# A change to a kernel

A Trainium2 kernel in raw Bass. Each change is traced through the code before it is run; then its result is given, and at the end why.

## The inputs

The reference program's inputs, by name, type and shape:

~~~text
L0_attn_X: float32 [2, 1024, 256]
L0_attn_ln_g: float32 [256]
L0_attn_ln_b: float32 [256]
L0_attn_Wq: float32 [256, 256]
L0_attn_bq: float32 [256]
L0_attn_Wk: float32 [256, 256]
L0_attn_bk: float32 [256]
L0_attn_Wv: float32 [256, 256]
L0_attn_bv: float32 [256]
L0_attn_Wo: float32 [256, 256]
L0_attn_bo: float32 [256]
L0_ffn_U: float32 [8, 256, 64]
L0_ffn_V: float32 [8, 64, 256]
L0_ffn_W1: float32 [256, 256]
L0_ffn_b1: float32 [256]
L0_ffn_W2: float32 [256, 8]
L0_ffn_b2: float32 [8]
~~~

## The kernel

This version passes the check below.

~~~python
from contextlib import ExitStack
import concourse.bass as bass
from concourse import mybir
ALU = mybir.AluOpType
ACT = mybir.ActivationFunctionType
AX = mybir.AxisListType
F32 = mybir.dt.float32
F32R = mybir.dt.float32r
BF16 = mybir.dt.bfloat16
I32 = mybir.dt.int32
P = 128
HEADS = 16
DH = 16
HPG = 4
VW = 32
CHUNK = 512
TPC = CHUNK // P
LN_EPS = 1e-5
MASKED = -1e30
RSQRT_MAGIC = float(0x5F3759DF)
RING = 3
STACKS = 3
PROBS = 3
ROWS = 2 * 3 * DH
def max_units(tiles):
    units = []
    for t in range(tiles):
        for k0 in range(0, (t + 1) * P, CHUNK):
            w = min(CHUNK, (t + 1) * P - k0)
            n = 4 if w == P else 2 if w == 2 * P else 1
            units += [(t, k0, w, tuple(range(j, j + n)), k0 + w == (t + 1) * P) for j in range(0, HPG, n)]
    return units
def score_steps(tiles):
    return [(c, kt, max(kt * P, c * CHUNK), kt == TPC * (c + 1) - 1)
            for c in range(tiles // TPC) for kt in range(TPC * (c + 1))]
def attention_order(b, groups, tiles, beside):
    units, steps = max_units(tiles), score_steps(tiles)
    U, ST = len(units), len(steps)
    per_chunk = [sum(u[0] // TPC == c for u in units) for c in range(tiles // TPC)]
    starts = [s for s in range(ST) if s == 0 or steps[s][0] != steps[s - 1][0]]
    order, issued, due = [], 0, []
    def issue_max(upto):
        nonlocal issued
        if issued == groups * U and due:
            order.append(("rows", b, *due.pop(0)[1:]))
        while issued < min(upto, groups * U):
            g, u = divmod(issued, U)
            order.append(("max", b, g, u))
            issued += 1
            c = units[u][0] // TPC
            if u == U - 1 or units[u + 1][0] // TPC != c:
                order.append(("split", b, g, c))
                due.append((issued + 3, g, c))
            while due and issued >= due[0][0]:
                order.append(("rows", b, *due.pop(0)[1:]))
    def target(k):
        first, second = per_chunk[0] + 6, U + 8
        if k < starts[1]:
            return first + (second - first) * k / starts[1]
        return second + (groups * U - second) * (k - starts[1]) / ((groups - 1) * ST - 3)
    issue_max(per_chunk[0] + 6)
    opening, order = order, []
    for k in range(groups * ST + 1):
        g, s = divmod(k, ST)
        for j in range(HPG):
            if k < groups * ST:
                if j == 0 and s in starts:
                    c = steps[s][0]
                    issue_max(g * U + sum(per_chunk[:c + 1]))
                    while due and (due[0][1], due[0][2]) <= (g, c):
                        order.append(("rows", b, *due.pop(0)[1:]))
                order.append(("score", b, g, s, j))
            issue_max(int(target(k + (j + 1) / HPG)))
            if j == 0 and k >= 2 and steps[(k - 2) % ST][3]:
                order.append(("drain", b, (k - 2) // ST, steps[(k - 2) % ST][0]))
            if j == 1 and k >= 3 and steps[(k - 3) % ST][3]:
                order.append(("turn", b, (k - 3) // ST, steps[(k - 3) % ST][0]))
        if k:
            order.append(("value", b, *divmod(k - 1, ST)))
        order += beside.get(k, [])
    return opening, order + [("drain", b, groups - 1, steps[-1][0]), ("turn", b, groups - 1, steps[-1][0])]
def woven(*lists):
    at = sorted(((i + 0.5) / len(l), n, i) for n, l in enumerate(lists) for i in range(len(l)))
    return [lists[n][i] for _, n, i in at]
def program_order(batches, groups, tiles, parts):
    C = tiles // TPC
    ks, pairs = range(parts), range(0, tiles, 2)
    def chunk_tiles(c):
        return range(c * TPC, (c + 1) * TPC)
    def begin(b, c):
        return ([("xt", b, c, k) for k in ks] + [("qk", b, m, c, w) for m in ks for w in range(2)]
                + [("stack", b, 0, c)])
    def residual(b, c):
        return [("ot", b, c, k) for k in ks] + [
            ("r1", b, t) for t in pairs if t in chunk_tiles(c)] + [("ln2", b, c * TPC, TPC)]
    def mixture(b, c):
        return ([("x1t", b, c, k) for k in ks], [("h", b, c, k) for k in ks] + [("lg", b, c), ("weigh", b, c)])
    def maps(b, c):
        ts = chunk_tiles(c)
        o = [[("vx", b, t)] * (t in ts) + [("avt", b, t - 1)] * (t - 1 in ts) + [("u", b, t - 2)] * (t - 2 in ts)
             for t in range(ts[0], ts[-1] + 3)]
        return [e for part in o for e in part]
    ST = len(score_steps(tiles))
    last = (groups - 1) * ST
    half = len(pairs) // 2
    vs = [[("v", b, t) for t in pairs] for b in range(batches)]
    third = [[("ln3", b, c * TPC, TPC) for c in range(C)] for b in range(batches)]
    order = [("load", 0)] + [("ln1", 0, c * TPC, TPC) for c in range(C)]
    for b in range(batches):
        res = [residual(b, c) for c in range(C)]
        mix = [mixture(b, c) for c in range(C)]
        m = [maps(b, c) for c in range(C)]
        beside = {last + 6: res[0], last + 10: mix[0][0], last + 11: mix[0][1][:parts]}
        for g in range(STACKS, groups):
            beside[(g - STACKS + 1) * ST] = [("stack", b, g, c) for c in range(C)]
        for i in range(2):
            beside[i] = vs[b][half + i:half + i + 1]
        if b:
            before = maps(b - 1, 1)
            beside[0] += before[9:] + third[b - 1][1:]
        opening, rest = attention_order(b, groups, tiles, beside)
        stacks = [("stack", b, g, c) for g in range(1, STACKS) for c in range(C)]
        if b == 0:
            order += begin(b, 0) + begin(b, 1) + woven(vs[0][:half], opening) + stacks
        else:
            order += third[b - 1][:1] + begin(b, 1) + before[:3] + woven(before[3:9], opening, vs[b][:half]) + stacks
        order += rest[:-1] + mix[0][1][parts:] + res[1][:0]
        order += rest[-1:] + [("alpha", b, 0)] + m[0][:2] + res[1][:parts] + m[0][2:6]
        (r4, r6, n) = res[1][parts:]
        order += [r4, m[0][6], r6, n] + m[0][7:10]
        turned, mixed = mix[1]
        if b + 1 < batches:
            nb = b + 1
            bc = begin(nb, 0)
            order += [("load", nb)] + m[0][10:11] + turned + m[0][11:] + mixed[:parts] + [("ln1", nb, 0, TPC)] + mixed[parts:]
            order += [("alpha", b, 1)] + bc[:parts] + [("ln1", nb, TPC, TPC)] + bc[parts:]
        else:
            order += m[0][10:11] + turned + m[0][11:] + mixed
            order += [("alpha", b, 1)] + m[1][:2] + third[b][:1] + m[1][2:-3] + [("ln3", b, TPC, 2)] + m[1][-3:] + [("ln3", b, TPC + 2, 2)]
    return order
def block_kernel(nc, x, vecs, rows, wq, wk, wv, wo, w1, w2, vt, ut, out):
    NB, S, D = x.shape
    T = S // P
    C = S // CHUNK
    KC = D // P
    E = w2.shape[1]
    ER = vt.shape[1]
    RC = ER // P
    G = HEADS // HPG
    PAIRS = HPG // 2
    units, steps = max_units(T), score_steps(T)
    U, ST = len(units), len(steps)
    order = program_order(NB, G, T, KC)
    x_v = x.rearrange("b (t p) d -> b p t d", p=P)
    out_v = out.rearrange("b (t p) d -> b p t d", p=P)
    with ExitStack() as ctx:
        def sb(name, shape, dt=F32):
            return ctx.enter_context(nc.sbuf_tensor(name, shape, dt))
        def sem(name):
            return ctx.enter_context(nc.semaphore(name))
        w_qk = sb("w_qk", [P, KC, 2, D])
        w_v = sb("w_v", [P, KC, D])
        w_o = sb("w_o", [P, KC, D])
        w_1 = sb("w_1", [P, KC, D])
        w_2 = sb("w_2", [P, KC, E])
        v_t = sb("v_t", [P, KC, ER])
        u_t = sb("u_t", [P, RC, D])
        cols = sb("cols", [P, 5, KC])
        flat = sb("flat", [P, 2 * D + E])
        ident = sb("ident", [P, P])
        ident_b = sb("ident_b", [P, P], BF16)
        mask = sb("mask", [P, P], BF16)
        x_in = sb("x_in", [P, T, D])
        x1 = sb("x1", [P, T, D])
        qk = sb("qk", [P, 2, 2, C, KC, CHUNK])
        va = sb("va", [P, T, HEADS, VW])
        stq = [sb(f"stq{i}", [P, C, HPG, CHUNK], F32R) for i in range(STACKS)]
        stk = [sb(f"stk{i}", [P, C, PAIRS, CHUNK], F32R) for i in range(STACKS)]
        pr = [sb(f"pr{i}", [P, HPG, CHUNK]) for i in range(PROBS)]
        mx = sb("mx", [P, 2, 2, HPG, TPC])
        mhl = sb("mhl", [P, 2, 2, HPG, TPC], F32R)
        mrow = sb("mrow", [2 * HPG * TPC, 2, P], F32R)
        av_raw = sb("av_raw", [P, 2, CHUNK])
        rs = sb("rs", [P, TPC, HPG])
        st6 = sb("st6", [P, T, 6])
        mv = sb("mv", [P, T, 2])
        nv = sb("nv", [P, 4, TPC])
        rstd = sb("rstd", [P, T])
        lg = sb("lg", [P, C, TPC, E])
        le = sb("le", [P, C, TPC, E])
        sm = sb("sm", [P, C, TPC])
        alpha = sb("alpha", [P, C, TPC, E])
        o_t = h_t = sb("o_t", [P, KC, CHUNK])
        x1_t = sb("x1_t", [P, KC, CHUNK])
        avx = sb("avx", [P, 2, ER])
        avt = sb("avt", [P, 2, ER])
        o_sb = y = x1
        xh = pr[0][:].rearrange("p h (t d) -> p (h t) d", d=D)
        xt = pr[2][:].rearrange("p (c k) s -> p c k s", c=C)
        ps = ctx.enter_context(nc.psum_tensor("ps", [P, 8, CHUNK], F32))
        values_bank, turn_bank = ps[:, 6, :], ps[:, 7, :]
        s_cols = sem("s_cols")
        s_flat = sem("s_flat")
        s_w = {n: sem(f"s_w_{n}") for n in ("qk", "v", "o", "1", "2", "vt", "ut")}
        s_x = [sem(f"s_x{i}") for i in range(T // 2)]
        s_ident = sem("s_ident")
        s_mask = sem("s_mask")
        s_stack_init = sem("s_stack_init")
        s_minus = sem("s_minus")
        s_ones = sem("s_ones")
        s_bo = sem("s_bo")
        s_dve = sem("s_dve")
        s_xh = sem("s_xh")
        s_act_full = sem("s_act_full")
        s_act_free = sem("s_act_free")
        s_dve_full = sem("s_dve_full")
        s_dve_free = sem("s_dve_free")
        s_high = sem("s_high")
        s_stack = [[sem(f"s_stack{i}_{c}") for c in range(C)] for i in range(STACKS)]
        s_split = sem("s_split")
        s_turned = sem("s_turned")
        s_turn_free = sem("s_turn_free")
        s_rows = [sem(f"s_rows{i}") for i in range(2)]
        s_causal = sem("s_causal")
        s_value = sem("s_value")
        s_drain = sem("s_drain")
        s_x1 = sem("s_x1_done")
        s_logits = sem("s_logits")
        s_weighed = sem("s_weighed")
        s_y = sem("s_y")
        s_out = sem("s_out")
        def count(*kinds):
            return {ev: n + 1 for n, ev in enumerate(e for e in order if e[0] in kinds)}
        n_act = count("xt", "score", "ot", "x1t", "h", "avt")
        n_dve = count("qk", "v", "max", "r1", "lg", "vx", "u")
        n_high = count("qk")
        n_ln1, n_ln2, n_ln3, n_weigh = count("ln1"), count("ln2"), count("ln3"), count("weigh")
        n_logits = count("lg")
        n_split, n_rows = count("split"), count("rows")
        n_turn = count("rows", "turn")
        n_value, n_drain = count("value"), count("drain")
        on_diagonal = [s for s, (c, kt, q0, _) in enumerate(steps) if q0 == kt * P]
        n_causal = {ev: n + 1 for n, ev in enumerate(e for e in order if e[0] == "value" and e[3] in on_diagonal)}
        LOADS = 16 * 6
        def act_bank(ev):
            return ps[:, RING + (n_act[ev] - 1) % RING, :]
        def dve_bank(ev):
            return ps[:, (n_dve[ev] - 1) % RING, :]
        def probs(b, g, s):
            return pr[(n_value["value", b, g, s] - 1) % PROBS]
        def stored(b):
            return sum(ev[1] < b for ev in n_ln3)
        def stack_of(b, g):
            return (b * G + g) % STACKS
        def last_step(c):
            return [s for s in range(ST) if steps[s][0] == c][-1]
        def span(c):
            return slice(c * CHUNK, (c + 1) * CHUNK)
        def tile(t):
            return slice(t * P, (t + 1) * P)
        block = ctx.enter_context(nc.Block())
        @block.sync
        def _(sp):
            def weight(dst, src, name):
                sp.dma_start(dst, src.rearrange("(k p) n -> p k n", p=P)).then_inc(s_w[name], 16)
            for ev in order:
                kind, b = ev[:2]
                if kind == "load":
                    for i in range(T // 2):
                        if b and i == 0:
                            sp.wait_ge(s_x1, n_ln2["ln2", b - 1, (C - 1) * TPC, TPC])
                        sp.dma_start(x_in[:, 2 * i:2 * i + 2, :], x_v[b, :, 2 * i:2 * i + 2, :]).then_inc(s_x[i], 16)
                        if b == 0 and i == 1:
                            sp.dma_start(cols[:], vecs.rearrange("p (v k) -> p v k", v=5)).then_inc(s_cols, 16)
                            weight(w_qk[:, :, 0, :], wq, "qk")
                            weight(w_qk[:, :, 1, :], wk, "qk")
                    if b == 0:
                        sp.dma_start(flat[:], rows.partition_broadcast(P)).then_inc(s_flat, 16)
                        weight(w_v[:], wv, "v")
                if kind == "stack":
                    _, _, g, c = ev
                    sp.wait_ge(s_dve_free, n_dve["qk", b, KC - 1, c, 1])
                    n = b * G + g
                    if n < STACKS:
                        sp.wait_ge(s_stack_init, n + 1)
                    else:
                        sp.wait_ge(s_value, n_value["value", *divmod(n - STACKS, G), ST - 1])
                    q, k = stq[stack_of(b, g)], stk[stack_of(b, g)]
                    two, one = slice(0, ROWS * 2 // 3), slice(ROWS * 2 // 3, ROWS)
                    heads = slice(2 * g * DH, 2 * (g + 1) * DH)
                    loads = [(k[two, c], qk[heads, 1, :, c]), (k[one, c], qk[heads, 1, 0, c])]
                    for i in range(2):
                        head = slice((2 * g + i) * DH, (2 * g + i + 1) * DH)
                        high = qk[head, 0, 0, c].rearrange("p m s -> p (m s)").unsqueeze(1)
                        loads += [(q[2 * i * DH:2 * (i + 1) * DH, c, 2 * i:2 * i + 2], high.to_broadcast([DH, 2, KC * CHUNK])),
                                  (q[one.start + i * DH:one.start + (i + 1) * DH, c, 2 * i:2 * i + 2], qk[head, 0, 1, c])]
                    for dst, src in loads:
                        sp.dma_start(dst.bitcast(F32), src).then_inc(s_stack[stack_of(b, g)][c], 16)
                    if n == 0 and c == C - 1:
                        weight(w_o[:], wo, "o")
                        weight(w_1[:], w1, "1")
                        weight(w_2[:], w2, "2")
                        weight(v_t[:], vt, "vt")
                        weight(u_t[:], ut, "ut")
                if kind == "rows":
                    _, _, g, c = ev
                    sp.wait_ge(s_turn_free, n_turn[ev])
                    sp.dma_start(stq[stack_of(b, g)][ROWS:ROWS + 2, c].bitcast(F32),
                                 mrow[:, c, :].bitcast(F32)).then_inc(s_rows[c], 16)
                if kind == "ln3":
                    _, _, t, n = ev
                    sp.wait_ge(s_y, n_ln3[ev])
                    sp.dma_start(out_v[b, :, t:t + n, :], y[:, t:t + n, :]).then_inc(s_out, 16)
            sp.wait_ge(s_out, 16 * stored(NB))
        @block.gpsimd
        def _(pool):
            pool.memset(ident[:], 0.0).then_inc(s_ident, 1)
            pool.memset(stq[0][0:ROWS].bitcast(F32), 0.0).then_inc(s_stack_init, 1)
            pool.wait_ge(s_ident, 1)
            pool.affine_select(out=ident[:], in_=ident[:], compare_op=ALU.not_equal, fill=1.0, base=0,
                               pattern=[[-1, P]], channel_multiplier=1).then_inc(s_ident, 1)
            pool.memset(ident_b[:], 0.0).then_inc(s_mask, 1)
            pool.memset(mask[:], 0.0).then_inc(s_mask, 1)
            pool.wait_ge(s_mask, 2)
            pool.affine_select(out=ident_b[:], in_=ident_b[:], compare_op=ALU.not_equal, fill=1.0, base=0,
                               pattern=[[-1, P]], channel_multiplier=1).then_inc(s_mask, 1)
            pool.affine_select(out=mask[:], in_=mask[:], compare_op=ALU.is_ge, fill=MASKED, base=0,
                               pattern=[[-1, P]], channel_multiplier=1).then_inc(s_mask, 1)
            pool.memset(va[:, :, :, DH:], 1.0).then_inc(s_ones, 1)
            for i in range(1, STACKS):
                pool.memset(stq[i][0:ROWS].bitcast(F32), 0.0).then_inc(s_stack_init, 1)
            pool.wait_ge(s_stack_init, STACKS)
            for i in range(STACKS):
                pool.memset(stk[i][ROWS:ROWS + 2].bitcast(F32), -1.0).then_inc(s_minus, 1)
                pool.wait_ge(s_minus, i + 1)
            for ev in order:
                kind, b = ev[:2]
                if kind == "ln1":
                    pool.wait_ge(s_flat, 16)
                    pool.wait_ge(s_xh, n_ln1[ev])
                    for t in range(ev[2], ev[2] + ev[3]):
                        pool.tensor_tensor(x_in[:, t, :], x_in[:, t, :], flat[:, D:2 * D], ALU.add).then_inc(s_bo, 1)
                if kind == "value" and ev in n_causal:
                    _, _, g, s = ev
                    q0 = steps[s][2]
                    blk = probs(b, g, s)[:, :, q0 % CHUNK:q0 % CHUNK + P]
                    pool.wait_ge(s_act_free, n_act["score", b, g, s, HPG - 1])
                    pool.affine_select(out=blk, in_=blk, compare_op=ALU.is_ge, fill=0.0, base=0,
                                       pattern=[[0, HPG], [1, P]], channel_multiplier=-1).then_inc(s_causal, 1)
        @block.scalar
        def _(act):
            act.wait_ge(s_cols, 16)
            for ev in order:
                kind, b = ev[:2]
                if kind in ("xt", "ot", "x1t", "h"):
                    _, _, c, k = ev
                    act.wait_ge(s_act_full, n_act[ev])
                    if kind == "xt":
                        ins = nc.scalar.activation(xt[:, c, k, :], act_bank(ev), ACT.Identity,
                                                   scale=cols[:, 0, k:k + 1], bias=cols[:, 1, k:k + 1])
                    elif kind == "h":
                        ins = nc.scalar.activation(h_t[:, k, :], act_bank(ev), ACT.Relu, bias=cols[:, 4, k:k + 1])
                    else:
                        ins = nc.scalar.activation((o_t if kind == "ot" else x1_t)[:, k, :], act_bank(ev), ACT.Copy)
                    ins.then_inc(s_act_free, 1)
                if kind == "qk":
                    _, _, m, c, w = ev
                    act.wait_ge(s_dve_full, n_dve[ev])
                    nc.scalar.activation(qk[:, w, 0, c, m].bitcast(F32R), dve_bank(ev),
                                         ACT.Identity, bias=cols[:, 2 + w, m:m + 1]).then_inc(s_high, 1)
                if kind == "score":
                    _, _, g, s, j = ev
                    c, kt, q0, _ = steps[s]
                    n = n_value["value", b, g, s]
                    if j == 0 and n > PROBS:
                        act.wait_ge(s_value, n - PROBS)
                    act.wait_ge(s_act_full, n_act[ev])
                    nc.scalar.activation(probs(b, g, s)[:, j, q0 - c * CHUNK:], act_bank(ev)[:, q0 - c * CHUNK:],
                                         ACT.Exp, scale=DH ** -0.5).then_inc(s_act_free, 1)
                if kind == "drain":
                    _, _, g, c = ev
                    act.wait_ge(s_value, n_value["value", b, g, last_step(c)])
                    n = n_drain[ev]
                    if n > 2:
                        before = [e for e in order if e[0] == "drain"][n - 3]
                        act.wait_ge(s_turned, n_turn["turn", *before[1:]])
                    nc.scalar.activation(av_raw[:, n % 2, :], values_bank, ACT.Copy).then_inc(s_drain, 1)
                if kind == "weigh":
                    c = ev[2]
                    act.wait_ge(s_logits, n_logits["lg", b, c])
                    nc.scalar.activation(le[:, c], lg[:, c], ACT.Exp).then_inc(s_weighed, 1)
                if kind == "avt":
                    t = ev[2]
                    act.wait_ge(s_act_full, n_act[ev])
                    if t >= 2:
                        act.wait_ge(s_dve_full, n_dve["u", b, t - 2])
                    nc.scalar.activation(avt[:, t % 2, :], act_bank(ev), ACT.Copy).then_inc(s_act_free, 1)
        @block.vector
        def _(dve):
            done = [0]
            def link(ins):
                done[0] += 1
                ins.then_inc(s_dve, 1)
                dve.wait_ge(s_dve, done[0])
            def make_rstd(ts):
                v, i, yy, t = (nv[:, n, :len(ts)] for n in range(4))
                span_ = slice(ts[0], ts[-1] + 1)
                link(nc.vector.tensor_scalar(v, mv[:, span_, 1], LN_EPS, None, ALU.add))
                link(nc.vector.tensor_scalar(i.bitcast(I32), v.bitcast(I32), 1, None, ALU.logical_shift_right))
                link(nc.vector.tensor_scalar(yy.bitcast(I32), i.bitcast(I32), -1.0, RSQRT_MAGIC, ALU.mult, ALU.add))
                for step in range(3):
                    link(nc.vector.tensor_tensor(t, yy, yy, ALU.mult))
                    link(nc.vector.scalar_tensor_tensor(i, t, -0.5, v, ALU.mult, ALU.mult))
                    dst = rstd[:, span_] if step == 2 else yy
                    link(nc.vector.scalar_tensor_tensor(dst, i, 1.5, yy, ALU.add, ALU.mult))
            def layer_norm(ts, dst, src, sem_):
                for t in ts:
                    ins = nc.vector.bn_stats(st6[:, t, :], src[:, t, :])
                link(ins)
                for t in ts:
                    ins = nc.vector.bn_aggr(mv[:, t, :], st6[:, t, :])
                link(ins)
                make_rstd(ts)
                for t in ts:
                    ins = nc.vector.tensor_scalar(dst[:, t, :], src[:, t, :], mv[:, t, 0:1], rstd[:, t:t + 1],
                                                  ALU.subtract, ALU.mult)
                ins.then_inc(sem_, 1)
            for ev in order:
                kind, b = ev[:2]
                if kind == "ln1":
                    _, _, t, n = ev
                    for i in range(t // 2, (t + n) // 2):
                        dve.wait_ge(s_x[i], 16 * (b + 1))
                    layer_norm(range(t, t + n), xh, x_in, s_xh)
                if kind == "qk":
                    _, _, m, c, w = ev
                    if n_high[ev] == 1:
                        dve.wait_ge(s_cols, 16)
                        dve.wait_ge(s_flat, 16)
                    dve.wait_ge(s_high, n_high[ev])
                    nc.vector.scalar_tensor_tensor(
                        qk[:, w, 1, c, m].bitcast(F32R), dve_bank(ev), cols[:, 2 + w, m:m + 1],
                        qk[:, w, 0, c, m], ALU.add, ALU.subtract).then_inc(s_dve_free, 1)
                if kind == "v":
                    t = ev[2]
                    dve.wait_ge(s_dve_full, n_dve[ev])
                    nc.vector.tensor_tensor(
                        va[:, t:t + 2, :, 0:DH],
                        dve_bank(ev).rearrange("p (t h d) -> p t h d", t=2, h=HEADS),
                        flat[:, 0:D].rearrange("p (h d) -> p h d", h=HEADS).unsqueeze(1).to_broadcast([P, 2, HEADS, DH]),
                        ALU.add).then_inc(s_dve_free, 1)
                if kind == "max":
                    _, _, g, u = ev
                    t, k0, w, heads, _ = units[u]
                    dve.wait_ge(s_dve_full, n_dve[ev])
                    dst = mx[:, t // TPC, k0 // CHUNK, heads[0]:heads[-1] + 1, t % TPC]
                    src = dve_bank(ev)[:, 0:len(heads) * w].rearrange("p (h k) -> p h k", k=w)
                    nc.vector.tensor_reduce(dst, src, AX.X, ALU.max).then_inc(s_dve_free, 1)
                    last_max = n_dve[ev]
                if kind == "split":
                    _, _, g, c = ev
                    dve.wait_ge(s_dve_free, last_max)
                    whole = mx[:, c, 0]
                    if c:
                        link(nc.vector.tensor_tensor(whole, mx[:, c, 0], mx[:, c, 1], ALU.max))
                    if n_split[ev] > 2:
                        dve.wait_ge(s_turned, n_turn["rows", *divmod(b * G + g - 1, G), c])
                    link(nc.vector.tensor_copy(mhl[:, c, 0], whole))
                    nc.vector.tensor_tensor(mhl[:, c, 1], whole, mhl[:, c, 0].bitcast(F32),
                                            ALU.subtract).then_inc(s_split, 1)
                if kind == "rows":
                    _, _, g, c = ev
                    dve.wait_ge(s_turned, n_turn[ev])
                    if b * G + g:
                        dve.wait_ge(s_rows[c], 16 * (b * G + g))
                    nc.vector.tensor_copy(mrow[:, c, :], turn_bank[0:2 * HPG * TPC, 0:P]).then_inc(s_turn_free, 1)
                if kind == "turn":
                    _, _, g, c = ev
                    dve.wait_ge(s_turned, n_turn[ev])
                    if b and g == 0 and c == 0:
                        dve.wait_ge(s_out, 16 * stored(b))
                    o4 = turn_bank.rearrange("p (t h v) -> p t h v", t=TPC, h=HPG)
                    link(nc.vector.reciprocal(rs[:], o4[:, :, :, DH]))
                    nc.vector.tensor_tensor(
                        o_sb[:, c * TPC:(c + 1) * TPC, g * HPG * DH:(g + 1) * HPG * DH].rearrange(
                            "p t (h d) -> p t h d", h=HPG),
                        o4[:, :, :, 0:DH], rs[:].unsqueeze(3).to_broadcast([P, TPC, HPG, DH]),
                        ALU.mult).then_inc(s_turn_free, 1)
                if kind == "r1":
                    t = ev[2]
                    dve.wait_ge(s_dve_full, n_dve[ev])
                    dve.wait_ge(s_bo, b * T + t + 2)
                    nc.vector.tensor_tensor(x_in[:, t:t + 2, :], dve_bank(ev).rearrange("p (t d) -> p t d", t=2),
                                            x_in[:, t:t + 2, :], ALU.add).then_inc(s_dve_free, 1)
                    dve.wait_ge(s_dve_free, n_dve[ev])
                if kind == "ln2":
                    layer_norm(range(ev[2], ev[2] + ev[3]), x1, x_in, s_x1)
                if kind == "lg":
                    c = ev[2]
                    dve.wait_ge(s_dve_full, n_dve[ev])
                    b2 = flat[:, 2 * D:].unsqueeze(1).to_broadcast([P, TPC, E])
                    nc.vector.tensor_tensor(lg[:, c], dve_bank(ev)[:, 0:TPC * E].rearrange("p (t e) -> p t e", t=TPC), b2,
                                            ALU.add).then_inc(s_dve_free, 1)
                    dve.wait_ge(s_dve_free, n_dve[ev])
                    link(nc.vector.tensor_reduce(sm[:, c], lg[:, c], AX.X, ALU.max))
                    nc.vector.tensor_tensor(lg[:, c], lg[:, c], sm[:, c].unsqueeze(2).to_broadcast([P, TPC, E]),
                                            ALU.subtract).then_inc(s_logits, 1)
                if kind == "alpha":
                    c = ev[2]
                    dve.wait_ge(s_weighed, n_weigh["weigh", b, c])
                    link(nc.vector.tensor_reduce(sm[:, c], le[:, c], AX.X, ALU.add))
                    link(nc.vector.reciprocal(sm[:, c], sm[:, c]))
                    link(nc.vector.tensor_tensor(alpha[:, c], le[:, c], sm[:, c].unsqueeze(2).to_broadcast([P, TPC, E]),
                                                 ALU.mult))
                if kind == "vx":
                    t = ev[2]
                    dve.wait_ge(s_dve_full, n_dve[ev])
                    if t >= 2:
                        dve.wait_ge(s_act_full, n_act["avt", b, t - 2])
                    nc.vector.tensor_tensor(
                        avx[:, t % 2, :].rearrange("p (e r) -> p e r", e=E),
                        dve_bank(ev).rearrange("p (e r) -> p e r", e=E),
                        alpha[:, t // TPC, t % TPC, :].unsqueeze(2).to_broadcast([P, E, ER // E]),
                        ALU.mult).then_inc(s_dve_free, 1)
                if kind == "u":
                    t = ev[2]
                    dve.wait_ge(s_dve_full, n_dve[ev])
                    nc.vector.tensor_tensor(x1[:, t, :], dve_bank(ev)[:, 0:D], x1[:, t, :], ALU.add).then_inc(s_dve_free, 1)
                if kind == "ln3":
                    dve.wait_ge(s_dve_free, n_dve["u", b, ev[2] + ev[3] - 1])
                    layer_norm(range(ev[2], ev[2] + ev[3]), y, x1, s_y)
        @block.tensor
        def _(pe):
            def take_act(ev):
                if n_act[ev] > RING:
                    pe.wait_ge(s_act_free, n_act[ev] - RING)
                return act_bank(ev)
            def take_dve(ev):
                if n_dve[ev] > RING:
                    pe.wait_ge(s_dve_free, n_dve[ev] - RING)
                return dve_bank(ev)
            def take_turn(ev):
                if n_turn[ev] > 1:
                    pe.wait_ge(s_turn_free, n_turn[ev] - 1)
            def weights(name, b, n=16):
                if b == 0:
                    pe.wait_ge(s_w[name], n)
            def turn(bank, src, c, k):
                for i in range(TPC):
                    last = nc.tensor.transpose(bank[:, tile(i)], src[:, c * TPC + i, tile(k)], ident[:])
                return last
            def product(out_, lhs, rhs, n):
                for k in range(n):
                    last = nc.tensor.matmul(out_, lhs(k), rhs(k), start=(k == 0), stop=(k == n - 1))
                return last
            pe.wait_ge(s_ident, 2)
            for ev in order:
                kind, b = ev[:2]
                if kind in ("xt", "ot", "x1t"):
                    _, _, c, k = ev
                    bank = take_act(ev)
                    if kind == "xt":
                        pe.wait_ge(s_xh, n_ln1["ln1", b, c * TPC, TPC])
                        src = xh
                    if kind == "ot":
                        pe.wait_ge(s_turn_free, n_turn["turn", b, G - 1, c])
                        src = o_sb
                    if kind == "x1t":
                        pe.wait_ge(s_x1, n_ln2["ln2", b, c * TPC, TPC])
                        src = x1
                    turn(bank, src, c, k).then_inc(s_act_full, 1)
                if kind == "qk":
                    _, _, m, c, w = ev
                    bank = take_dve(ev)
                    weights("qk", b, 32)
                    pe.wait_ge(s_act_free, n_act["xt", b, c, KC - 1])
                    product(bank, lambda k: w_qk[:, k, w, tile(m)], lambda k: xt[:, c, k, :], KC).then_inc(s_dve_full, 1)
                if kind == "v":
                    t = ev[2]
                    bank = take_dve(ev)
                    weights("v", b)
                    for i in range(2):
                        c, n = divmod(t + i, TPC)
                        last = product(bank[:, i * D:(i + 1) * D], lambda k: xt[:, c, k, tile(n)], lambda k: w_v[:, k, :], KC)
                    last.then_inc(s_dve_full, 1)
                if kind == "max":
                    _, _, g, u = ev
                    t, k0, w, heads, diagonal = units[u]
                    q, k = stq[stack_of(b, g)], stk[stack_of(b, g)]
                    if t % TPC == 0 and k0 == 0 and heads[0] == 0:
                        pe.wait_ge(s_stack[stack_of(b, g)][t // TPC], LOADS * ((b * G + g) // STACKS + 1))
                        if b == 0 and g == 0:
                            pe.wait_ge(s_mask, 4)
                    bank = take_dve(ev)
                    for i, j in enumerate(heads):
                        last = nc.tensor.matmul(bank[:, i * w:(i + 1) * w], q[0:ROWS, t // TPC, j, tile(t % TPC)],
                                                k[0:ROWS, k0 // CHUNK, j % 2, 0:w], start=True, stop=not diagonal)
                        if diagonal:
                            last = nc.tensor.matmul(bank[:, (i + 1) * w - P:(i + 1) * w], ident_b[:], mask[:],
                                                    start=False, stop=True)
                    last.then_inc(s_dve_full, 1)
                if kind == "rows":
                    _, _, g, c = ev
                    pe.wait_ge(s_split, n_split["split", b, g, c])
                    take_turn(ev)
                    nc.tensor.transpose(turn_bank[0:2 * HPG * TPC, 0:P],
                                        mhl[:, c].rearrange("p a h t -> p (a h t)").bitcast(F32),
                                        ident[:]).then_inc(s_turned, 1)
                if kind == "score":
                    _, _, g, s, j = ev
                    c, kt, q0, _ = steps[s]
                    if kt == 0 and j == 0:
                        if b == g == c == 0:
                            pe.wait_ge(s_minus, STACKS)
                        pe.wait_ge(s_rows[c], 16 * (b * G + g + 1))
                    bank = take_act(ev)
                    nc.tensor.matmul(bank[:, q0 - c * CHUNK:], stk[stack_of(b, g)][0:ROWS + 2, kt // TPC, j % 2, tile(kt % TPC)],
                                     stq[stack_of(b, g)][0:ROWS + 2, c, j, q0 - c * CHUNK:],
                                     start=True, stop=True).then_inc(s_act_full, 1)
                if kind == "value":
                    _, _, g, s = ev
                    c, kt, q0, ends = steps[s]
                    if ev in n_causal:
                        pe.wait_ge(s_causal, n_causal[ev])
                    else:
                        pe.wait_ge(s_act_free, n_act["score", b, g, s, HPG - 1])
                    if n_value[ev] == 1:
                        pe.wait_ge(s_ones, 1)
                    if g == 0:
                        pe.wait_ge(s_dve_free, n_dve["v", b, kt // 2 * 2])
                    if kt == 0:
                        if n_drain["drain", b, g, c] > 1:
                            pe.wait_ge(s_drain, n_drain["drain", b, g, c] - 1)
                    for j in range(HPG):
                        last = nc.tensor.matmul(values_bank[j * VW:(j + 1) * VW, q0 - c * CHUNK:],
                                                va[:, kt, g * HPG + j, :], probs(b, g, s)[:, j, q0 - c * CHUNK:],
                                                start=(kt == 0), stop=ends)
                    last.then_inc(s_value, 1)
                if kind == "turn":
                    _, _, g, c = ev
                    n = n_drain["drain", b, g, c]
                    pe.wait_ge(s_drain, n)
                    take_turn(ev)
                    for i in range(TPC):
                        last = nc.tensor.transpose(turn_bank[:, tile(i)], av_raw[:, n % 2, tile(i)], ident[:])
                    last.then_inc(s_turned, 1)
                if kind == "r1":
                    t = ev[2]
                    bank = take_dve(ev)
                    weights("o", b)
                    pe.wait_ge(s_act_free, n_act["ot", b, t // TPC, KC - 1])
                    for i in range(2):
                        last = product(bank[:, i * D:(i + 1) * D], lambda k: o_t[:, k, tile((t + i) % TPC)], lambda k: w_o[:, k, :], KC)
                    last.then_inc(s_dve_full, 1)
                if kind == "h":
                    _, _, c, m = ev
                    bank = take_act(ev)
                    weights("1", b)
                    pe.wait_ge(s_act_free, n_act["x1t", b, c, KC - 1])
                    product(bank, lambda k: w_1[:, k, tile(m)], lambda k: x1_t[:, k, :], KC).then_inc(s_act_full, 1)
                if kind == "lg":
                    c = ev[2]
                    bank = take_dve(ev)
                    weights("2", b)
                    pe.wait_ge(s_act_free, n_act["h", b, c, KC - 1])
                    for i in range(TPC):
                        last = product(bank[:, i * E:(i + 1) * E], lambda k: h_t[:, k, tile(i)],
                                       lambda k: w_2[:, k, :], KC)
                    last.then_inc(s_dve_full, 1)
                if kind == "vx":
                    t = ev[2]
                    bank = take_dve(ev)
                    weights("vt", b)
                    product(bank, lambda k: x1_t[:, k, tile(t % TPC)], lambda k: v_t[:, k, :], KC).then_inc(s_dve_full, 1)
                if kind == "avt":
                    t = ev[2]
                    bank = take_act(ev)
                    pe.wait_ge(s_dve_free, n_dve["vx", b, t])
                    for r in range(RC):
                        last = nc.tensor.transpose(bank[:, tile(r)], avx[:, t % 2, tile(r)], ident[:])
                    last.then_inc(s_act_full, 1)
                if kind == "u":
                    t = ev[2]
                    bank = take_dve(ev)
                    weights("ut", b)
                    pe.wait_ge(s_act_free, n_act["avt", b, t])
                    product(bank[:, 0:D], lambda k: avt[:, t % 2, tile(k)], lambda k: u_t[:, k, :], RC).then_inc(s_dve_full, 1)
def kernel(**inputs):
    import numpy as np
    import concourse.bacc as bacc
    from concourse.bass_utils import run_bass_kernel_spmd
    a = {k: np.asarray(v) for k, v in inputs.items()}
    x = a["L0_attn_X"]
    D = x.shape[-1]
    n = D // P
    def by_pairs(v):
        return v.reshape(-1, HEADS // HPG, 2, n, DH).transpose(0, 3, 1, 2, 4).reshape(v.shape)
    def by_partition(v):
        return v.reshape(n, P).T
    vecs = np.concatenate([by_partition(v) for v in (
        a["L0_attn_ln_g"], a["L0_attn_ln_b"], by_pairs(a["L0_attn_bq"]), by_pairs(a["L0_attn_bk"]), a["L0_ffn_b1"])], axis=1)
    rows = np.concatenate([a["L0_attn_bv"], a["L0_attn_bo"], a["L0_ffn_b2"]])
    ins = {
        "x": x, "vecs": vecs, "rows": rows,
        "wq": by_pairs(a["L0_attn_Wq"]), "wk": by_pairs(a["L0_attn_Wk"]), "wv": a["L0_attn_Wv"], "wo": a["L0_attn_Wo"],
        "w1": a["L0_ffn_W1"], "w2": a["L0_ffn_W2"],
        "vt": a["L0_ffn_V"].transpose(2, 0, 1).reshape(D, -1),
        "ut": a["L0_ffn_U"].transpose(0, 2, 1).reshape(-1, D),
    }
    nc = bacc.Bacc("TRN2", target_bir_lowering=False, num_devices=1)
    arrays, args = {}, []
    for name, v in ins.items():
        v = np.ascontiguousarray(v)
        arrays[f"in_{name}"] = v
        args.append(nc.dram_tensor(f"in_{name}", v.shape, mybir.dt.from_np(v.dtype), kind="ExternalInput").ap())
    out = nc.dram_tensor("out_y", x.shape, mybir.dt.from_np(x.dtype), kind="ExternalOutput").ap()
    block_kernel(nc, *args, out)
    r = run_bass_kernel_spmd(nc, [arrays], core_ids=[0])
    return r.results[0]["out_y"]
~~~

## The check

Each version is built for the chip and then run in the instruction-level simulator with its race detector on. The run must end, and the outputs must be finite and agree with the reference within bounds. A version can fail by a data race, a semaphore race, a deadlock, NaN or inf, wrong values, a read of memory that it has not written, or a refusal by the build. The simulator fills memory that was never written with NaN and refuses most reads of bytes that still belong to an earlier tile. The race detector takes semaphore waits and drains, with what follows from them, as order. Queue order serves between TensorE's matmuls and transposes, except in the row-tile case below; on another engine it does not order a compute instruction's write after an earlier compute instruction's read, whatever the distance. It also counts as data races, when nothing orders them, two engines on one PSUM bank and 32-partition quadrant, reads included; two matmuls from different row tiles of one tiling mode into one bank and quadrant; and two Pool instructions in which different Q7 cores both read or both write the same 16 partitions, the cores being counted from each operand's start partition. A wait on an engine's compute instruction covers its earlier compute instructions. Most reads of SBUF or PSUM bytes last written under another tensor's name are refused, padding included.

## Change 1, to the kernel above

~~~diff
--- before.py
+++ after.py
@@ -34,51 +34,57 @@
     return [(c, kt, max(kt * P, c * CHUNK), kt == TPC * (c + 1) - 1)
             for c in range(tiles // TPC) for kt in range(TPC * (c + 1))]
 def attention_order(b, groups, tiles, beside):
+    chunks = tiles // TPC
     units, steps = max_units(tiles), score_steps(tiles)
-    U, ST = len(units), len(steps)
-    per_chunk = [sum(u[0] // TPC == c for u in units) for c in range(tiles // TPC)]
-    starts = [s for s in range(ST) if s == 0 or steps[s][0] != steps[s - 1][0]]
+    blocks = [(i - c, c) for i in range(groups + chunks - 1) for c in range(chunks) if 0 <= i - c < groups]
+    todo = [(g, u) for g, c in blocks for u, unit in enumerate(units) if unit[0] // TPC == c]
+    at = [(g, s) for g, c in blocks for s, step in enumerate(steps) if step[0] == c]
+    first_step = [at.index((g, min(s for s, step in enumerate(steps) if step[0] == c))) for g, c in blocks]
+    needed = [sum(units[u][0] // TPC == c for u in range(len(units))) for _, c in blocks]
+    needed = [sum(needed[:i + 1]) for i in range(len(blocks))]
+    course = [(0, needed[0] + 6), (first_step[2], needed[2] + 3), (first_step[-1] - 3, needed[-1])]
     order, issued, due = [], 0, []
     def issue_max(upto):
         nonlocal issued
-        if issued == groups * U and due:
+        if issued == len(todo) and due:
             order.append(("rows", b, *due.pop(0)[1:]))
-        while issued < min(upto, groups * U):
-            g, u = divmod(issued, U)
+        while issued < min(upto, len(todo)):
+            g, u = todo[issued]
             order.append(("max", b, g, u))
             issued += 1
-            c = units[u][0] // TPC
-            if u == U - 1 or units[u + 1][0] // TPC != c:
+            if issued in needed:
+                g, c = blocks[needed.index(issued)]
                 order.append(("split", b, g, c))
                 due.append((issued + 3, g, c))
             while due and issued >= due[0][0]:
                 order.append(("rows", b, *due.pop(0)[1:]))
     def target(k):
-        first, second = per_chunk[0] + 6, U + 8
-        if k < starts[1]:
-            return first + (second - first) * k / starts[1]
-        return second + (groups * U - second) * (k - starts[1]) / ((groups - 1) * ST - 3)
-    issue_max(per_chunk[0] + 6)
+        for (k0, n0), (k1, n1) in zip(course, course[1:]):
+            if k < k1:
+                return n0 + (n1 - n0) * (k - k0) / (k1 - k0)
+        return len(todo)
+    issue_max(course[0][1])
     opening, order = order, []
-    for k in range(groups * ST + 1):
-        g, s = divmod(k, ST)
+    for k in range(len(at) + 3):
         for j in range(HPG):
-            if k < groups * ST:
-                if j == 0 and s in starts:
-                    c = steps[s][0]
-                    issue_max(g * U + sum(per_chunk[:c + 1]))
-                    while due and (due[0][1], due[0][2]) <= (g, c):
+            if k < len(at):
+                if j == 0 and k in first_step:
+                    n = first_step.index(k)
+                    issue_max(needed[n])
+                    while due and blocks.index(due[0][1:]) <= n:
                         order.append(("rows", b, *due.pop(0)[1:]))
-                order.append(("score", b, g, s, j))
+                order.append(("score", b, *at[k], j))
             issue_max(int(target(k + (j + 1) / HPG)))
-            if j == 0 and k >= 2 and steps[(k - 2) % ST][3]:
-                order.append(("drain", b, (k - 2) // ST, steps[(k - 2) % ST][0]))
-            if j == 1 and k >= 3 and steps[(k - 3) % ST][3]:
-                order.append(("turn", b, (k - 3) // ST, steps[(k - 3) % ST][0]))
-        if k:
-            order.append(("value", b, *divmod(k - 1, ST)))
+            for behind, when, kind in ((2, 0, "drain"), (3, 1, "turn")):
+                if j == when and 0 <= k - behind < len(at) and steps[at[k - behind][1]][3]:
+                    order.append((kind, b, at[k - behind][0], steps[at[k - behind][1]][0]))
+        if 0 < k <= len(at):
+            order.append(("value", b, *at[k - 1]))
+            g, s = at[k - 1]
+            if s == len(steps) - 1 and g + STACKS < groups:
+                order += [("stack", b, g + STACKS, c) for c in range(chunks)]
         order += beside.get(k, [])
-    return opening, order + [("drain", b, groups - 1, steps[-1][0]), ("turn", b, groups - 1, steps[-1][0])]
+    return opening, order
 def woven(*lists):
     at = sorted(((i + 0.5) / len(l), n, i) for n, l in enumerate(lists) for i in range(len(l)))
     return [lists[n][i] for _, n, i in at]
@@ -100,8 +106,6 @@
         o = [[("vx", b, t)] * (t in ts) + [("avt", b, t - 1)] * (t - 1 in ts) + [("u", b, t - 2)] * (t - 2 in ts)
              for t in range(ts[0], ts[-1] + 3)]
         return [e for part in o for e in part]
-    ST = len(score_steps(tiles))
-    last = (groups - 1) * ST
     half = len(pairs) // 2
     vs = [[("v", b, t) for t in pairs] for b in range(batches)]
     third = [[("ln3", b, c * TPC, TPC) for c in range(C)] for b in range(batches)]
@@ -110,9 +114,8 @@
         res = [residual(b, c) for c in range(C)]
         mix = [mixture(b, c) for c in range(C)]
         m = [maps(b, c) for c in range(C)]
-        beside = {last + 6: res[0], last + 10: mix[0][0], last + 11: mix[0][1][:parts]}
-        for g in range(STACKS, groups):
-            beside[(g - STACKS + 1) * ST] = [("stack", b, g, c) for c in range(C)]
+        beside = {35: res[0][:parts], 36: res[0][parts:], 39: mix[0][0], 40: mix[0][1][:1], 41: mix[0][1][1:parts],
+                  42: mix[0][1][parts:], 44: [("alpha", b, 0)] + m[0][:1], 45: m[0][1:2], 46: m[0][2:4], 47: m[0][4:6]}
         for i in range(2):
             beside[i] = vs[b][half + i:half + i + 1]
         if b:
@@ -124,8 +127,8 @@
             order += begin(b, 0) + begin(b, 1) + woven(vs[0][:half], opening) + stacks
         else:
             order += third[b - 1][:1] + begin(b, 1) + before[:3] + woven(before[3:9], opening, vs[b][:half]) + stacks
-        order += rest[:-1] + mix[0][1][parts:] + res[1][:0]
-        order += rest[-1:] + [("alpha", b, 0)] + m[0][:2] + res[1][:parts] + m[0][2:6]
+        order += rest
+        order += res[1][:parts]
         (r4, r6, n) = res[1][parts:]
         order += [r4, m[0][6], r6, n] + m[0][7:10]
         turned, mixed = mix[1]
@@ -463,7 +466,7 @@
                     whole = mx[:, c, 0]
                     if c:
                         link(nc.vector.tensor_tensor(whole, mx[:, c, 0], mx[:, c, 1], ALU.max))
-                    if n_split[ev] > 2:
+                    if b * G + g:
                         dve.wait_ge(s_turned, n_turn["rows", *divmod(b * G + g - 1, G), c])
                     link(nc.vector.tensor_copy(mhl[:, c, 0], whole))
                     nc.vector.tensor_tensor(mhl[:, c, 1], whole, mhl[:, c, 0].bitcast(F32),
~~~

### Trace

1. The diff, hunk by hunk.
 - `attention_order`, setup: `blocks`, `todo`, `at`, `first_step`, `needed` and `course` replace `per_chunk` and `starts`. This reorders `max`, `split`, `rows`, `score`, `value`, `drain` and `turn`. It touches mx, mhl, mrow, stq, stk, pr, all PSUM banks and their semaphores.
 - `issue_max` and `target`: maxes now come from `todo`, and splits fall at the boundaries in `needed`.
 - Main loop: runs over `len(at) + 3`. `stack` events for g+STACKS are emitted here.
 - `program_order`: `ST` and `last` go, `beside` gets fixed keys 35 to 47, and the tail now starts `order += rest`, then `res[1][:parts]`.
 - DVE `split`: the guard becomes `if b * G + g`, touching mhl and s_turned.

2. Sizes. `dve_bank(ev).rearrange("p (t d) -> p t d", t=2)` on 512 columns gives D = 256 and KC = 2. G = 4. The keys up to 47, `before[9:]` and the r4/r6 unpacking fit T = 8 and C = 2. Units of chunk 0: t=0 gives 1, t=1 gives 2, t=2 gives 4, t=3 gives 4, so 11. Chunk 1: 5+6+8+8 = 27. Steps: 4 for chunk 0 and 8 for chunk 1.

3. The new block order. i=0 gives (0,0). i=1 gives (1,0),(0,1). i=2 gives (2,0),(1,1). i=3 gives (3,0),(2,1). i=4 gives (3,1). `needed` = 11, 22, 49, 60, 87, 98, 125, 152. `first_step` = 0, 4, 8, 16, 20, 28, 32, 40. `course` = (0,17), (8,52), (37,152). In a middle trip, k=16 is the first step of (2,0), and `issue_max(60)` has by then been called. In the last trips, k=50 with j=0 and j=1 satisfies neither the drain nor the turn bound wrongly: drain (3,1) falls at k=49 and turn at k=50, both inside range(51). The attention counts agree.

4. The split guard. Does `n_turn["rows", prev, c]` exist, and does it come earlier? For split (1,0), prev is (0,0,0), whose rows is issued at `issued == 14`, while split (1,0) comes at 22. The last, (3,1) at 152, needs rows (2,1), issued at 128. The old test `n_split > 2` would have skipped the second split, (1,0); the new guard does not, though DVE's own rows (0,0), earlier on its queue, has already waited for the same s_turned count, so mhl[:, 0] is safe there either way. The guard `if b * G + g` stands.

5. The opening for b = 0, by hand. `issue_max(17)` emits max (0,u=0..10). At issued = 11, split (0,0) follows and due = (14,0,0). Then `todo[11..13]` gives max (1,0), (1,1), (1,2). At 14, rows (0,0) is appended. Then come three more maxes of group 1. The old opening took `divmod(issued, U)` with U = 38, so all 17 maxes belonged to group 0. Group 1 is new in the opening.

6. Which data does max of group 1 need, and who loads it? On PE, unit 0 has t=0, k0=0, heads[0]=0, so `pe.wait_ge(s_stack[stack_of(b, g)][t // TPC], LOADS * ((b * G + g) // STACKS + 1))` becomes s_stack[1][0] ≥ 96. Its increments come only from SP's `stack` event for (0,1,0): six loads of 16 give 96. The value is right; the question is when SP reaches that event.

7. SP's place for that event. The order for b = 0 is `begin(b, 0) + begin(b, 1) + woven(vs[0][:half], opening) + stacks`, unchanged. `begin` holds only stack g=0. Stack g=1 sits in `stacks`, after the whole woven opening. Most opening kinds mean nothing to SP, so could it run ahead? `max`, `split` and `v` have no SP branch. `rows` has one: `sp.wait_ge(s_turn_free, n_turn[ev])`, with n_turn = 1 for the first rows. SP therefore stops at rows (0,0) before issuing stack (0,1,0).

8. Who raises s_turn_free to 1? Only DVE's `rows` copy and the `turn` products increment it. The first of these is rows (0,0), which waits `dve.wait_ge(s_turned, 1)`. s_turned reaches 1 from PE's transpose in rows (0,0). PE walks `order` in program order, and that event lies after max (0,1,u=0). PE is held there by the wait in step 6.

9. The cycle:
 - PE at max (g=1,u=0) waits for s_stack[1][0] ≥ 96.
 - SP's stack (0,1,0) is queued behind SP's rows (0,0), which waits for s_turn_free ≥ 1.
 - DVE's rows (0,0) waits for s_turned ≥ 1. DVE in fact stops earlier, at `dve.wait_ge(s_dve_full, ...)` of max (1,0), which PE never issues.
 - PE's rows (0,0) is behind max (g=1,u=0).
 Could `woven` move rows ahead of that max? It sorts by position inside each list, so it keeps the opening's internal order and only interleaves the two `v` events. No other engine increments s_stack[1][0]. The cycle holds on every timing.

10. A second place: mx between same-chunk blocks. Split (0,0) ends with a subtract that reads mx[:, 0, 0] and increments s_split without a DVE wait. The next DVE maxes, of group 1, write mx[:, 0, 0, 0:4, 0]. In the old order the neighbour was chunk 1 of the same group, and a `rows` wait on s_turned (PE having waited for s_split) came before mx[:, 0] was rewritten. Now max (1,0) comes directly after the split: in `woven` the split is at 11.5/19 = 0.605 and the max at 12.5/19 = 0.658, with the second `v` only at 0.75. PE's take_dve wait reaches back three DVE bank users, all before the split. This write after a read on DVE is unordered, and the check does not take queue order for it. Blocks (2,1) and (3,1) repeat it in chunk 1. The write in the first pair, however, lies behind the s_dve_full wait that step 9 leaves unmet, so the run does not reach it.

11. The remaining places. In-loop `stack` for g=3 is emitted after value (0, s=11), at at-index 15 and so k=16; `n_value["value", 0, 0, 11]` exists, and max (3,0) starts at issued = 87. From `course`, 87 is reached near k = 18, later than k = 16, so SP's order raises no second cycle there. `beside` 35 follows turn (3,0), which is at k = 34, so `ot` finds its o_sb. No new buffer is allocated, so there is no space question.

12. Weighing. Two faults stand: the wait cycle of steps 7 to 9, certain and within the first batch's opening, and the mx hazard of step 10, which lies behind it on the DVE queue. The cycle is met first. The forecast is that the run stops with PE waiting for group 1's stacks, SP for s_turn_free and DVE for s_dve_full.

Verdict before the run: it deadlocks (chance of passing: 2 in 100).

### Result

The version deadlocked.

~~~text
DeadlockException: Deadlock detected!
simulate(): machine quiescent with 41 timeline(s) still parked — deadlock:
  core 0 I-1608: parked on SemWait { wait: SyncWait { sync_type: semaphore, id: 123, ant_name: Some("s_dve_full"), wait_mode: sem_ge_imm, wait_value: Some(21), wait_reg: None }, receive_overhead_ns: 7 }
  core 0 I-282: parked on SemWait { wait: SyncWait { sync_type: semaphore, id: 122, ant_name: Some("s_act_free"), wait_mode: sem_ge_imm, wait_value: Some(8), wait_reg: None }, receive_overhead_ns: 35 }
[cut]
~~~

## Trying a fix

Steps 5 to 9 found the cycle: `s_dve_full` 21 is 8 `qk`, one `v`, 11 maxes, then group 1's first; `s_act_free` 8 is Pool's first causal wait. Both batch branches need `stacks` before the weave. Step 10's `mx` overwrite needs a wait on `s_split`.

~~~diff
--- before.py
+++ after.py
@@ -125,7 +125,7 @@
         stacks = [("stack", b, g, c) for g in range(1, STACKS) for c in range(C)]
         if b == 0:
-            order += begin(b, 0) + begin(b, 1) + woven(vs[0][:half], opening) + stacks
+            order += begin(b, 0) + begin(b, 1) + stacks + woven(vs[0][:half], opening)
         else:
-            order += third[b - 1][:1] + begin(b, 1) + before[:3] + woven(before[3:9], opening, vs[b][:half]) + stacks
+            order += third[b - 1][:1] + begin(b, 1) + stacks + before[:3] + woven(before[3:9], opening, vs[b][:half])
         order += rest
         order += res[1][:parts]
@@ -472,4 +472,5 @@
                     nc.vector.tensor_tensor(mhl[:, c, 1], whole, mhl[:, c, 0].bitcast(F32),
                                             ALU.subtract).then_inc(s_split, 1)
+                    dve.wait_ge(s_split, n_split[ev])
                 if kind == "rows":
                     _, _, g, c = ev
~~~

Only SP handles `stack`, and the moved events wait on `qk` products and on values already earlier in `order`, so the cycle opens in every batch. Waiting for `n_split[ev]` orders the subtract's read before the next max; the count is the event's own. Buffers and increments stay unchanged. The remaining risk is a race in the staggered chunk order that the deadlock hid; the recount of ring, turn and stack waits found none. Chance of passing: 87 in 100.

The patched version passed the check.

The passing run confirms that no deadlock remains and that the check finds no race in the staggered order; the patched version was not run on a chip. The patch cures the cycle. In the first batch the moved events also wait for `s_stack_init`, not for values; Pool raises it before its walk of `order`, so that wait closes no cycle. The `s_split` hunk was not tested alone, so its need is not proven by a run. It holds DVE after every split, though only the neighbouring same-chunk blocks need it; that overlap is given up.

## Why change 1 failed

The rule comes from the code: each engine issues its stream in the order of `order`, and `wait_ge` blocks that stream. An event that a waiting engine depends on must therefore not stand, on its own engine's queue, behind something that the waiting engine supplies later. Before the change the opening's 17 maxes all belonged to group 0, so `stacks` after the weave still came before group 1's first max.

The second rule is the check's: queue order on DVE does not order a write after an earlier read. Before the change, maxes of the other chunk and a `rows` event, for which PE had waited on `s_split`, stood between a split's read of `mx` and the next write there. The staggered order puts two blocks of one chunk side by side and removes that.

A chip would hang too, since the cycle lies in the program's own semaphore waits and does not depend on timing. The Trainium skill's page on debugging hangs names an unsatisfiable set of semaphore waits as a cause.

The trace in hindsight. The forecast was right, and steps 6 to 9 decided it.

Step 10's second fault, the DVE write of `mx` after the split's unordered read, was not reached in the deadlocked run. The patched version closes it with a wait on `s_split` after each split.

To carry over. When a reorder pulls a consumer's first use of a group ahead, check on the loading engine's own queue that the load event stands before any event that waits for something the consumer issues later.
